# A change to a kernel

A Trainium2 kernel in raw Bass. Each change is traced through the code before it is run; then its result is given, and at the end why.

## The inputs

The reference program's inputs, by name, type and shape:

~~~text
r_x: float32 [1024, 2048]
ids: int32 [1024, 4]
tbl_0: float32 [10000, 4]
tbl_1: float32 [10000, 4]
tbl_2: float32 [1000000, 4]
tbl_3: float32 [1000, 4]
W_top1: float32 [2560, 512]
b_top1: float32 [512]
W_top2: float32 [512, 256]
b_top2: float32 [256]
W_top3: float32 [256, 1]
L0_rec_er_W1: float32 [2048, 2048]
L0_rec_er_b1: float32 [2048]
L0_rec_er_g1: float32 [2048]
L0_rec_er_be1: float32 [2048]
L0_rec_er_W2: float32 [2048, 2048]
L0_rec_er_b2: float32 [2048]
L0_rec_ei_W1: float32 [2048, 2048]
L0_rec_ei_b1: float32 [2048]
L0_rec_ei_g1: float32 [2048]
L0_rec_ei_be1: float32 [2048]
L0_rec_ei_W2: float32 [2048, 2048]
L0_rec_ei_b2: float32 [2048]
L0_rec_Wq_r: float32 [512, 512]
L0_rec_bq_r: float32 [512]
L0_rec_Wq_i: float32 [512, 512]
L0_rec_bq_i: float32 [512]
L0_rec_Wk_r: float32 [512, 512]
L0_rec_bk_r: float32 [512]
L0_rec_Wk_i: float32 [512, 512]
L0_rec_bk_i: float32 [512]
L0_rec_Wv_r: float32 [512, 512]
L0_rec_bv_r: float32 [512]
L0_rec_Wv_i: float32 [512, 512]
L0_rec_bv_i: float32 [512]
L0_rec_Wo_r: float32 [512, 512]
L0_rec_bo_r: float32 [512]
L0_rec_Wo_i: float32 [512, 512]
L0_rec_bo_i: float32 [512]
L0_rec_int_Wr: float32 [4, 512, 512]
L0_rec_int_Wi: float32 [4, 512, 512]
L0_rec_meas_Mr: float32 [512, 512]
L0_rec_meas_Mi: float32 [512, 512]
L0_rec_post_W: float32 [512, 512]
L0_rec_post_b: float32 [512]
L0_rec_post_g: float32 [512]
L0_rec_post_be: float32 [512]
~~~

## The kernel

This version passes the check below. Parts that the changes do not touch are left out, as marked.

~~~python
from contextlib import ExitStack
import numpy as np
import concourse.bass as bass
from concourse import mybir
F32 = mybir.dt.float32
F32R = mybir.dt.float32r
BF16 = mybir.dt.bfloat16
I32 = mybir.dt.int32
ALU = mybir.AluOpType
ACT = mybir.ActivationFunctionType
AX = mybir.AxisListType
P = 128
B = 1024
HID = 2048
D = 512
N = 4
HEADS = 8
HD = D // HEADS
KT = HID // P
KQ = 4
PIECES = KT // KQ
HALF = 512
LN_EPS = 1e-5
ENC_TILES = HID // P
TOP_TILES = D // P
L1_TILES = 2 * ENC_TILES + TOP_TILES
# ... lines 27 to 32 stand in the diff
(LATER_QKV, LATER_INT, LATER_MR, LATER_MI, LATER_POST, LATER_TOP1, LATER_TOP2, LATER_WO,
# ... lines 34 to 57 stand in the diff
        self.s_loaded = [sem(f"s_{c}_loaded") for c in "ri"]
# ... lines 59 to 87 stand in the diff
            return ctx.enter_context(nc.sbuf_tensor(name, shape, dt))
        self.strength = sb("strength", [P, ROW_TILES, N, N])
# ... lines 90 to 101 stand in the diff
            sems.append(ctx.enter_context(nc.semaphore(name)))
            return sems[-1]
        PLACES = 4
# ... lines 105 to 111 stand in the diff
            load_sb = buf("load_sb", [P, PLACES, B])
            with ExitStack() as statistics:
                shift, dev, dev_sum, dev_sq, mean_bc, rstd_bc = (
                    statistics.enter_context(nc.sbuf_tensor(name, [P, B], F32))
                    for name in ("shift", "dev", "dev_sum", "dev_sq", "mean_bc", "rstd_bc"))
            later = buf("later", [P, SPLIT_PLACES, 2, SPLIT_WIDTH], F32R)
            bias = buf("bias_cols", [P, ALL_TILES])
            ln_g = buf("ln_g", [P, 2 * ENC_TILES])
            ln_b = buf("ln_b", [P, 2 * ENC_TILES])
# ... lines 121 to 132 stand in the diff
        w_rounded = sem("w_rounded")
        w_split = sem("w_split")
        piece_used = sem("piece_used")
        loaded = [sem(f"loaded{j}") for j in range(PLACES)]
# ... lines 137 to 143 stand in the diff
        ln_step = sem("ln_step")
        part_means = sem("part_means")
# ... lines 146 to 165 left out
        def _(sp):
# ... lines 167 to 174 left out
            def load(source, j, before):
                if not (isinstance(before, int) and before == 0):
                    sp.wait_ge(load_used[j], before)
                sp.dma_start(load_sb[:, j, :], source).then_inc(loaded[j], 16)
# ... lines 179 to 247 left out
            def split(tile, first=False):
                for q in range(PIECES):
                    pool.wait_ge(w_loaded[q], 16 * (tile + 1))
                    if not first:
                        pool.wait_ge(piece_used, PIECES * (tile - 1) + q + 1)
                    pool.tensor_tensor(w[0][:, q, :], w_stage[:, q, :], zeros[:], ALU.add) \
                        .then_inc(w_rounded, 1)
                    pool.wait_ge(w_rounded, PIECES * tile + q + 1)
                    pool.tensor_tensor(w[1][:, q, :], w_stage[:, q, :], w[0][:, q, :].bitcast(F32),
                                       ALU.subtract).then_inc(w_split, 1)
# ... lines 258 to 408 left out
        def _(dve):
# ... lines 410 to 489 left out
            with dve.Fori(0, SPLITS // SPLIT_PLACES) as i:
                for c in range(SPLIT_PLACES):
                    dve.wait_ge(later_rounded, SPLIT_PLACES * i + c + 1)
                    dve.tensor_tensor(later[:, c, 1, :], load_sb[:, c, :], later[:, c, 0, :].bitcast(F32),
# ... lines 494 to 509 stand in the diff
        def sem(name):
# ... lines 511 to 533 stand in the diff
        bank_full = sem("bank_full")
# ... lines 535 to 545 left out
        same_row_set = sem("same_row_set")
# ... lines 547 to 553 stand in the diff
        FILLS = 4 * DK + 2 * SETS
# ... lines 555 to 561 stand in the diff
                sp.sem_inc(o_stored[j], 16)
            def store_o(tile):
                for h in range(HEADS):
                    sp.wait_ge(o_out, 2 + HEADS * tile + h + 1)
                    sp.dma_start(scr["o"][tile, h], o_sb[:, h % OUTS, :, :].rearrange("p n b -> p (n b)")) \
                        .then_inc(o_stored[h % OUTS], 16)
            with sp.Fori(0, ROW_TILES - 1) as tile:
                for c in range(2):
# ... lines 570 to 578 stand in the diff
            pool.memset(ident[:], 0.0).then_inc(consts_set, 1)
            pool.memset(spread_t[:], 0.0).then_inc(consts_set, 1)
# ... lines 581 to 587 stand in the diff
                        out=strength[:, tile, n, :], out_offset=None, in_=t[f"tbl_{n}"],
# ... lines 589 to 593 left out
        def _(pe):
            def fill_bank(tile, x, products):
                pe.wait_ge(bank_read, FILLS * tile + x + 1)
# ... lines 597 to 599 left out
                last.then_inc(bank_full, 1)
# ... lines 601 to 662 left out
            pe.sem_inc(bank_full, FILLS)
# ... lines 664 to 669 left out
        @block.scalar
# ... lines 671 to 677 stand in the diff
            def read_qk(tile, et, m):
                act.wait_ge(bank_full, FILLS * (tile + 1) + 4 * et + m + 1)
                if m == 0:
                    act.wait_ge(scores_done, HEADS * tile + 2 * et + 2)
                imag, par = m // 2, et % 2
                here = slice(imag * HD, (imag + 1) * HD)
# ... lines 684 to 703 left out
            def read_o(tile, h):
                act.wait_ge(o_done, 4 + HEADS * tile + h + 1)
                act.wait_ge(o_stored[h % OUTS], 16 * (HEADS // OUTS * tile + h // OUTS + 1))
                act.activation(o_sb[:, h % OUTS, :, :].rearrange("p n (g b) -> p g n b", b=GR),
                               ps_o[h % 2].rearrange("p (g n b) -> p g n b", n=N, b=GR), ACT.Identity,
                               bias=v_bias[:, h:h + 1]).then_inc(o_out, 1)
# ... lines 710 to 735 left out
        def _(dve):
# ... lines 737 to 792 left out
            def turn(tile, pair):
                dve.wait_ge(o_done, HEADS * tile + 2 * pair + 2)
# ... lines 795 to 800 left out
            def attend(tile, more):
                for h in range(HEADS):
                    keep_own_row(tile, h)
                magnitudes(tile)
# ... lines 805 to 810 stand in the diff
                    for pair in range(2 * half, 2 * half + 2):
# ... lines 812 to 814 left out
            split_s(0, 1)
# ... lines 816 to 823 stand in the diff
                      for part in ("hi", "lo")]
        self.stage = ctx.enter_context(nc.sbuf_tensor("int_stage", [P, 2, KH, 2, EH], F32))
        self.matrix_stage = self.stage[:].rearrange("p j k m e -> p (j k m e)")
        self.rounded = ctx.enter_context(nc.semaphore("int_rounded"))
        self.loaded = [ctx.enter_context(nc.semaphore(f"int_loaded{kh}")) for kh in range(2)]
        self.split = [ctx.enter_context(nc.semaphore(f"int_split{kh}")) for kh in range(2)]
        self.state_loaded = [ctx.enter_context(nc.semaphore(f"int_state_loaded{n}")) for n in range(N)]
        self.state_ready = ctx.enter_context(nc.semaphore("int_state_ready"))
    def load(self, eng, source, n, kh):
        if n:
            eng.wait_ge(self.split[kh], n)
        eng.dma_start(self.stage[:, kh, :, :, :].rearrange("p k m e -> p (k m e)"),
                      source[n, :, kh * KH * D:(kh + 1) * KH * D]).then_inc(self.loaded[kh], 16)
    def load_split(self, eng, later, n):
        for m in range(2):
            for x in range(2):
                eng.dma_start(self.parts[x][:, n, :, 1 + m, :].bitcast(F32),
                              later[LATER_INT + 2 * n + m, :, x * SPLIT_WIDTH:(x + 1) * SPLIT_WIDTH]
                              .rearrange("p (k e) -> p k e", k=DK)).then_inc(self.state_loaded[n], 16)
    def negate(self, act, n):
        act.wait_ge(self.state_loaded[n], 64)
        for x in range(2):
            last = act.activation(self.parts[x][:, n, :, 0, :], self.parts[x][:, n, :, 2, :].bitcast(F32),
                                  ACT.Copy, scale=-1.0)
        last.then_inc(self.state_ready, 1)
    def round(self, act, n):
        for kh in range(2):
            hi = self.parts[0][:, n, KH * kh:KH * (kh + 1), :, :]
            act.wait_ge(self.loaded[kh], 16 * (n + 1))
            act.activation(hi[:, :, 1:3, :], self.stage[:, kh, :, :, :], ACT.Copy)
            act.activation(hi[:, :, 0, :], self.stage[:, kh, :, 1, :], ACT.Copy, scale=-1.0) \
                .then_inc(self.rounded, 1)
    def low(self, eng, n, kh):
        hi, lo = (x[:, n, KH * kh:KH * (kh + 1), :, :] for x in self.parts)
        eng.wait_ge(self.rounded, 2 * n + kh + 1)
        eng.tensor_tensor(lo[:, :, 1:3, :], self.stage[:, kh, :, :, :], hi[:, :, 1:3, :].bitcast(F32),
                          ALU.subtract)
        eng.tensor_tensor(lo[:, :, 0, :], hi[:, :, 2, :].bitcast(F32), self.stage[:, kh, :, 1, :],
                          ALU.subtract).then_inc(self.split[kh], 1)
def load_later_matrix(eng, later, at, parts, done):
    for h in range(2):
        for x in range(2):
            eng.dma_start(parts[x][:, KH * h:KH * (h + 1), :].rearrange("p k e -> p (k e)").bitcast(F32),
                          later[at + h, :, x * SPLIT_WIDTH:(x + 1) * SPLIT_WIDTH]).then_inc(done, 16)
# ... lines 868 to 874 stand in the diff
        places = [x[:, at:at + self.PLACES * DK * D].rearrange("p (w k e) -> p w k e", w=self.PLACES, k=DK)
# ... lines 876 to 923 stand in the diff
            for kh in range(2):
                int_w.load(pool, t["int_w"], 0, kh)
            for n in range(N):
                for kh in range(2):
                    int_w.low(pool, n, kh)
                    if n + 1 < N:
# ... lines 930 to 945 stand in the diff
                    dve.wait_ge(attn_rounded, FILLS * tile + DK * c + et + 1)
# ... lines 947 to 955 stand in the diff
                    split_o(tile + 1, c)
# ... lines 957 to 959 left out
        def _(pe):
            pe.sem_inc(bank_read, FILLS)
            with pe.Fori(0, ROW_TILES) as tile:
                for c in range(2):
                    pe.wait_ge(wo_loaded[c], 64)
                    pe.wait_ge(o_split, 2 * tile + c + 1)
                    for et in range(DK):
                        pe.wait_ge(bank_read, FILLS * tile + DK * c + et + 1)
                        n = 0
# ... lines 969 to 975 stand in the diff
        @block.scalar
# ... lines 977 to 983 stand in the diff
                    for et in range(KH * kh, KH * (kh + 1)):
                        x = DK * c + et
                        act.wait_ge(bank_full, FILLS * (tile + 1) + x + 1)
                        act.activation(attn_sb[:, kh, 0, et % KH, :], banks[:, x, :], ACT.Identity,
                                       bias=wo_bias[:, c, et:et + 1]).then_inc(attn_rounded, 1)
                    act.wait_ge(attn_rounded, FILLS * tile + DK * c + KH * (kh + 1))
                    act.wait_ge(bank_read, FILLS * (tile + 1) + DK * c + KH * (kh + 1))
                    act.dma_start(scr["attn"][tile, c, kh],
                                  attn_sb[:, kh, :, :, :].rearrange("p a k x -> p (a k x)").bitcast(F32)) \
                        .then_inc(attn_stored[kh], 16)
            for n in range(N):
                for c in range(2):
                    project(n, c)
                int_w.round(act, n)
# ... lines 998 to 1050 stand in the diff
                  for i in range(2)]
        sup_t = [meas.sup_t,
                 [a[:].rearrange("p s a k x -> p (s a k x)")[:, i * 2 * DK * HALF:(i + 1) * 2 * DK * HALF]
                  .rearrange("p (c k x) -> p c k x", c=2, k=DK) for i in range(2)]]
        amp_t = [meas.amp, [x[:, 0, :, :] for x in sup_t[0]]]
        z_t = [[x[:, 1, :, :] for x in sup_t[0]], [x[:, 0, :, :] for x in sup_t[1]]]
        h1_t = [[x[:, 1, :, :] for x in sup_t[1]], meas.amp]
        h2 = y[:, 0:2, :]
        y_out = y_sum[0:1, :]
        TOP2_WIDTH = D // 2
        MR, MI, NEG_MI = meas.MR, meas.MI, meas.NEG_MI
# ... lines 1062 to 1068 stand in the diff
        ri_out = sem("ri_out")
        mag2_done = sem("mag2_done")
# ... lines 1071 to 1086 left out
        tiny_set = sem("tiny_set")
# ... lines 1088 to 1123 left out
        NORM_GROUPS = (slice(0, 4), slice(4, 6), slice(6, 7), slice(7, 8))
# ... lines 1125 to 1156 left out
        def rows(h):
            return slice(h * HALF, (h + 1) * HALF)
        block = ctx.enter_context(nc.Block())
        ROOT_SCALE = float(2 ** 15)
        COS_SCALE = 4.0 / ROOT_SCALE ** 2
        TINY = 1e-26
# ... lines 1163 to 1186 stand in the diff
                load_a(tile, tile)
                store(tile - BEHIND, tile - BEHIND, 0)
            for tile in range(BEHIND):
                load_a(tile + ROW_TILES, tile)
# ... lines 1191 to 1195 left out
            def stored(u):
                sp.wait_ge(sup_stored, 16 * (u + 2))
            def load_tile(tile):
                sp.dma_start(places[tile % 2], scr["sup"][tile].rearrange("c p e -> p c e")) \
# ... lines 1200 to 1249 left out
            sp.wait_ge(y_stored, 16)
        @block.gpsimd
# ... lines 1252 to 1263 stand in the diff
                pool.wait_ge(part_done, N * TURN + n + 1)
                int_w.load_split(pool, scr["later"], n)
        @block.tensor
        def _(pe):
            def chunk_of_state(u, j, x, n):
                c, kh = x // 2, x % 2
                cols = slice(1, 3) if c == 0 else slice(0, 2)
# ... lines 1271 to 1313 left out
            def turn(tile):
# ... lines 1315 to 1321 left out
                    pe.wait_ge(sup_split, at - 1)
                out_bank = turn_bank(tile)
# ... lines 1324 to 1330 stand in the diff
            turn(2)
            turn(3)
# ... lines 1333 to 1356 left out
            def measure(n, m):
                real, imag = ([x[:, c, :, :] for x in sup_t[n // DK]] for c in range(2))
                terms = [(m_real, real), (m_neg, imag)] if m else [(m_imag, real), (m_real, imag)]
# ... lines 1360 to 1422 left out
        def _(act):
            act.sem_inc(ri_out, 4)
# ... lines 1425 to 1430 stand in the diff
                act.activation(s_raw[:, j, :, :].rearrange("p i j -> p (i j)"), flat, ACT.Copy)
                act.activation(s_scaled[:, j, :, :].rearrange("p i j -> p (i j)"), flat, ACT.Copy,
                               scale=1.0 / COS_SCALE).then_inc(s_ready, 1)
            def read(u, j, pairs=range(2)):
                for pair in pairs:
                    states = slice(2 * pair, 2 * pair + 2)
                    act.wait_ge(part_done, N * u + 2 * (pair + 1))
# ... lines 1438 to 1444 left out
            def roots(u):
                act.wait_ge(mag2_done, u + 1)
                act.activation(root, mag2_flat, ACT.Abs_reciprocal_sqrt, scale=ROOT_SCALE ** 2,
                               bias=tiny[:]).then_inc(root_done, 1)
# ... lines 1449 to 1494 left out
            def square_tile(tile):
# ... lines 1496 to 1498 left out
                act.activation(unread[:], places[tile % 2].rearrange("p c e -> p (c e)"), ACT.Square,
                               accum_out=norm[:, tile:tile + 1]).then_inc(tile_squared, 1)
# ... lines 1501 to 1507 stand in the diff
                if tile < 2:
                    act.wait_ge(tile_loaded[tile % 2], 16 * 3)
                act.activation(places[tile % 2], places[tile % 2], ACT.Copy,
                               scale=norm[:, tile:tile + 1]).then_inc(scaled, 1)
# ... lines 1512 to 1520 left out
            def amp_root(n):
                part = m_sq[:, n % 2, 0, :]
# ... lines 1523 to 1539 left out
                act.dma_start(places[tile % 2], scr["sup"][tile].rearrange("c p e -> p c e")) \
# ... lines 1541 to 1646 left out
        def _(dve):
# ... lines 1648 to 1712 left out
            def iteration(u, j):
                products(u)
                magnitudes(u + 1)
                cosines(u)
# ... lines 1717 to 1722 stand in the diff
                for j in range(2):
# ... lines 1724 to 1730 left out
            def invert(group):
                dve.wait_ge(norm_done, group + 1)
                cols_of_group = norm[:, NORM_GROUPS[group]]
                dve.reciprocal(cols_of_group, cols_of_group).then_inc(inverted, 1)
            def low_tile(tile):
                dve.wait_ge(sup_rounded, at_turn(tile) + 1)
                hi, lo = turned_parts(tile)
# ... lines 1738 to 1856 left out
def build(nc, t, out):
    scr = {"u": nc.dram_tensor("u_scratch", [ALL_TILES, P, B], F32, kind="Internal").ap(),
           "h": nc.dram_tensor("h_scratch", [2 * ENC_TILES, P, B], F32, kind="Internal").ap()}
    scr["o"] = nc.dram_tensor("o_scratch", [ROW_TILES, HEADS, P, NB], F32, kind="Internal").ap()
    scr["attn"] = nc.dram_tensor("attn_scratch", [ROW_TILES, 2, 2, P, 2 * KH * NB], F32, kind="Internal").ap()
    scr["later"] = nc.dram_tensor("later_scratch", [SPLITS, P, 2 * SPLIT_WIDTH], F32, kind="Internal").ap()
# ... lines 1863 to 1878 stand in the diff
        return np.concatenate([v.reshape(-1, P).T for v in vectors], axis=1)
    def lhs_tiles(*mats):
        m = np.concatenate(mats, axis=1)
        return m.reshape(m.shape[0] // P, P, -1, P).transpose(2, 1, 0, 3).reshape(-1, P, m.shape[0])
# ... lines 1883 to 1886 left out
    int_w = np.stack([f[e + w].reshape(N, 2, EH, DK, P) for w in ("int_Wr", "int_Wi")]) \
        .transpose(2, 1, 5, 4, 0, 3)
    later = np.concatenate(
# ... lines 1890 to 1926 left out
~~~

## The check

Each version is built for the chip and then run in the instruction-level simulator with its race detector on. The run must end, and the outputs must be finite and agree with the reference within bounds. A version can fail by a data race, a semaphore race, a deadlock, NaN or inf, wrong values, a read of memory that it has not written, or a refusal by the build. The simulator fills memory that was never written with NaN and refuses most reads of bytes that still belong to an earlier tile.

## Change 1, to the kernel above

~~~diff
--- before.py
+++ after.py
@@ -27,6 +27,7 @@
 ALL_TILES = L1_TILES + 2 * ENC_TILES
 JOBS = 4
 PARTS = ((0, 0), (0, 1), (1, 0))
+PAIRS = ((0, 1), (0, 2), (0, 3), (1, 2), (1, 3), (2, 3))
 SPLIT_PLACES = 3
 SPLIT_PER_PAIR = 2 * SPLIT_PLACES
 SPLIT_WIDTH = 1024
@@ -34,24 +35,17 @@
  SPLITS) = 0, 12, 20, 22, 24, 26, 28, 29, 33
 SETS = 4
 GROUPS = 16
+GR = P // GROUPS
+TOKENS = 4 * GR
+SUBS = GROUPS // SETS
+NB = N * P
 ROW_TILES = B // P
 DK = D // P
-class AttentionInputs:
-    PLACE = (0, 4, 1, 5, 2, 3)
-    FREED_BY = (0, 0, 1, 1, 2, 3)
+KH = DK // 2
+EH = D // 2
+class Links:
+    O_PLACES = 4
     def __init__(self, ctx, nc):
-        def sb(name, shape, dt=F32):
-            return ctx.enter_context(nc.sbuf_tensor(name, shape, dt))
-        self.mats = sb("qkv", [P, 6, 2, DK, D], F32R)
-        self.q_cat = sb("q_cat", [P, 2, 2, GROUPS, P // GROUPS * N])
-        self.spread_t = sb("spread_t", [P, 2, 2, SETS, GROUPS // SETS, P // GROUPS * N])
-        si = [sb(f"si_{part}", [P, DK, SETS, P], F32R) for part in ("hi", "lo")]
-        self.k_both = sb("k_both", [P, 2, 2, 2, GROUPS, P // GROUPS * N])
-        self.v_sb = sb("v_sb", [P, SETS, HEADS, 2, HD])
-        self.s_stage = [sb(f"s{c}_stage", [P, DK, N, P]) for c in "ri"]
-        sr = [sb(f"sr_{part}", [P, DK, SETS, P], F32R) for part in ("hi", "lo")]
-        self.s = [sr, si]
-    def set_semaphores(self, ctx, nc):
         def sem(name):
             return ctx.enter_context(nc.semaphore(name))
         self.mat_loaded = [sem(f"mat_loaded{m}") for m in range(6)]
@@ -59,29 +53,90 @@
         self.s_rounded = sem("s_rounded")
         self.s_split = sem("s_split")
         self.u_stored = [sem(f"u_stored{j}") for j in range(2)]
+        self.o_stored = [sem(f"o_stored{j}") for j in range(self.O_PLACES)]
+        self.wo_loaded = [sem(f"wo_loaded{c}") for c in range(2)]
+        self.o_loaded = [sem(f"o_loaded{c}") for c in range(2)]
+        self.o_rounded = sem("o_rounded")
+        self.o_split = sem("o_split")
+        self.attn_stored = [sem(f"attn_stored{j}") for j in range(2)]
+        self.a_loaded = [sem(f"a_loaded{x}") for x in range(4)]
+class AttentionBuffers:
+    PLACE = (4, 5, 2, 3, 0, 1)
+    FREED_BY = (0, 1, 2, 3, 0, 1)
+    def __init__(self, ctx, nc, links):
+        def sb(name, shape, dt=F32):
+            return ctx.enter_context(nc.sbuf_tensor(name, shape, dt))
+        self.links = links
+        self.v_sb = sb("v_sb", [P, SETS, HEADS, 2, HD])
+        self.k_both = sb("k_both", [P, 2, 2, 2, GROUPS, TOKENS])
+        self.s_stage = [sb(f"s{c}_stage", [P, DK, N, P]) for c in "ri"]
+        sr = [sb(f"sr_{part}", [P, DK, SETS, P], F32R) for part in ("hi", "lo")]
+        self.q_cat = sb("q_cat", [P, 2, 2, GROUPS, TOKENS])
+        self.masked = sb("masked", [P, SETS, 2 * N, GR])
+        self.scores = sb("scores", [P, HEADS, SETS, 2, N])
+        self.mag = sb("mag", [P, HEADS * SETS, N])
+        self.top = sb("top", [P, HEADS * SETS])
+        self.total = sb("total", [P, HEADS * SETS])
+        self.same_row = sb("same_row", [P, GR])
+        self.mag_eps = sb("mag_eps", [P, 1])
+        sb("attention_gap", [P, 56])
+        self.mats = sb("qkv", [P, 6, 2, DK, D], F32R)
+        si = [sb(f"si_{part}", [P, DK, SETS, P], F32R) for part in ("hi", "lo")]
+        self.spread_t = sb("spread_t", [P, 2, 2, SETS, SUBS, TOKENS])
+        self.o_sb = sb("o_sb", [P, links.O_PLACES, N, P])
+        self.spread = sb("spread", [P, HEADS // 2, SETS, N, GR])
+        self.ident = sb("ident", [P, P])
+        self.s = [sr, si]
     def part(self, x, m):
         return self.mats[:, self.PLACE[m], x]
     def load_mat(self, eng, scr, m):
         load_later_matrix(eng, scr["later"], LATER_QKV + 2 * m, [self.part(x, m) for x in range(2)],
-                          self.mat_loaded[m])
+                          self.links.mat_loaded[m])
     def load_s(self, eng, scr, tile, c, ks=range(DK)):
         source = scr["u"][L1_TILES + ENC_TILES * c:L1_TILES + ENC_TILES * (c + 1)] \
             .rearrange("(n k) p (t b) -> t p k n b", k=DK, b=P)
         for k in ks:
-            eng.dma_start(self.s_stage[c][:, k, :, :], source[tile, :, k, :, :]).then_inc(self.s_loaded[c], 16)
+            eng.dma_start(self.s_stage[c][:, k, :, :], source[tile, :, k, :, :]) \
+                .then_inc(self.links.s_loaded[c], 16)
     def split_s(self, dve, tile, c):
-        GR = P // GROUPS
         for k in range(DK):
             stage_k = self.s_stage[c][:, k, :, :].rearrange("p n (g b) -> p g n b", b=GR)
             hi_k = self.s[c][0][:, k, :, :].rearrange("p s (u n b) -> p (s u) n b", n=N, b=GR)
-            dve.tensor_copy(hi_k, stage_k).then_inc(self.s_rounded, 1)
+            dve.tensor_copy(hi_k, stage_k).then_inc(self.links.s_rounded, 1)
         for k in range(DK):
             stage_k = self.s_stage[c][:, k, :, :].rearrange("p n (g b) -> p g n b", b=GR)
             hi_k = self.s[c][0][:, k, :, :].rearrange("p s (u n b) -> p (s u) n b", n=N, b=GR)
             lo_k = self.s[c][1][:, k, :, :].rearrange("p s (u n b) -> p (s u) n b", n=N, b=GR)
-            dve.wait_ge(self.s_rounded, DK * (2 * tile + c) + k + 1)
+            dve.wait_ge(self.links.s_rounded, DK * (2 * tile + c) + k + 1)
             last = dve.tensor_tensor(lo_k, stage_k, hi_k.bitcast(F32), ALU.subtract)
-        last.then_inc(self.s_split, 1)
+        last.then_inc(self.links.s_split, 1)
+class ProjectionBuffers:
+    def __init__(self, ctx, nc, links):
+        def sb(name, shape, dt=F32):
+            return ctx.enter_context(nc.sbuf_tensor(name, shape, dt))
+        self.links = links
+        sb("projection_gap", [P, (76864 + 2 * 16384 - 106496) // 4])
+        self.o_stage = sb("o_stage", [P, 2, DK, NB])
+        o_r = sb("o_r", [P, 2, DK, NB], F32R)
+        self.wo = sb("wo", [P, 2, 2, DK, D], F32R)
+        o_i = sb("o_i", [P, 2, DK, NB], F32R)
+        self.o = [o_r, o_i]
+        self.attn_sb = sb("attn_sb", [P, 2, 2, KH, NB], F32R)
+    def load_o(self, eng, scr, tile, c):
+        for a in range(2):
+            eng.dma_start(self.o_stage[a * HD:(a + 1) * HD, c, :, :],
+                          scr["o"][tile, a::2, c * HD:(c + 1) * HD, :].rearrange("k d x -> d k x")) \
+                .then_inc(self.links.o_loaded[c], 16)
+    def load_wo(self, eng, scr, c):
+        load_later_matrix(eng, scr["later"], LATER_WO + 2 * c, [self.wo[:, c, x] for x in range(2)],
+                          self.links.wo_loaded[c])
+    def split_o(self, dve, tile, c):
+        hi, lo = (self.o[c][:, x] for x in range(2))
+        dve.wait_ge(self.links.o_loaded[c], 32 * (tile + 1))
+        dve.tensor_copy(hi, self.o_stage[:, c, :, :]).then_inc(self.links.o_rounded, 1)
+        dve.wait_ge(self.links.o_rounded, 2 * tile + c + 1)
+        dve.tensor_tensor(lo, self.o_stage[:, c, :, :], hi.bitcast(F32), ALU.subtract) \
+            .then_inc(self.links.o_split, 1)
 class AttentionConstants:
     def __init__(self, ctx, nc):
         def sb(name, shape, dt=F32):
@@ -90,12 +145,14 @@
         self.qk_bias = sb("qk_bias", [P, 5, DK])
         self.v_bias = sb("v_bias", [P, HEADS])
         self.ids = sb("ids", [P, ROW_TILES, N], I32)
+        self.wo_bias = sb("wo_bias", [P, 2, DK])
         self.loaded = ctx.enter_context(nc.semaphore("a_consts_loaded"))
     def load(self, eng, t):
         eng.dma_start(self.qk_bias[:, 0:4, :], t["qk_bias"]).then_inc(self.loaded, 16)
         eng.dma_start(self.v_bias[:], t["v_bias"]).then_inc(self.loaded, 16)
         eng.dma_start(self.ids[:], t["ids"]).then_inc(self.loaded, 16)
-def encoders_phase(nc, t, scr, att_ctx, att_consts):
+        eng.dma_start(self.wo_bias[:], t["wo_bias"]).then_inc(self.loaded, 16)
+def encoders_phase(nc, t, scr, att_ctx, att_consts, links):
     with ExitStack() as ctx:
         sems = []
         def sem(name):
@@ -105,7 +162,6 @@
         with ExitStack() as buffers:
             def buf(name, shape, dt=F32):
                 return buffers.enter_context(nc.sbuf_tensor(name, shape, dt))
-            mov = [buf("mov_hi", [P, KT, B], F32R), buf("mov_lo", [P, KT, B], F32R)]
             w_stage = buf("w_stage", [P, PIECES, KQ * P])
             w = [buf("w_hi", [P, PIECES, KQ * P], F32R), buf("w_lo", [P, PIECES, KQ * P], F32R)]
             out_sb = buf("out_sb", [P, 2, B])
@@ -121,12 +177,12 @@
             averager = buf("averager", [P, P])
             eps = buf("eps", [P, 1])
             zeros = buf("zeros", [P, KQ * P])
+            mov = [buf("mov_hi", [P, KT, B], F32R), buf("mov_lo", [P, KT, B], F32R)]
         gelu_sb = load_sb[:, 2:4, :]
-        att = AttentionInputs(att_ctx, nc)
+        att = AttentionBuffers(att_ctx, nc, links)
         ps = ctx.enter_context(nc.psum_tensor("ps", [P, 2, B], F32))
         ps_mean = ctx.enter_context(nc.psum_tensor("ps_mean", [P, B], F32))
         ps_var = ctx.enter_context(nc.psum_tensor("ps_var", [P, B], F32))
-        att.set_semaphores(att_ctx, nc)
         consts_loaded = sem("consts_loaded")
         consts_set = sem("consts_set")
         w_loaded = [sem(f"w_loaded{q}") for q in range(PIECES)]
@@ -137,7 +193,7 @@
         load_used = [sem(f"load_used{j}") for j in range(PLACES)]
         hi_filled = sem("hi_filled")
         tile_out = sem("tile_out")
-        stored = att.u_stored
+        stored = links.u_stored
         centred = sem("centred")
         squared = sem("squared")
         tile_summed = sem("tile_summed")
@@ -494,16 +550,12 @@
                                       ALU.subtract).then_inc(later_split, 1)
             for c in range(SPLIT_PLACES):
                 dve.wait_ge(later_stored[c], 16 * (SPLITS // SPLIT_PLACES + 1))
-            dve.wait_ge(att.s_loaded[0], 16 * DK)
+            dve.wait_ge(links.s_loaded[0], 16 * DK)
             att.split_s(dve, 0, 0)
     return sorted(x.num for x in sems), att
-GR = P // GROUPS
-TOKENS = 4 * GR
-SUBS = GROUPS // SETS
-NB = N * P
 SCALE = float(HD) ** -0.5
 MAG_EPS = 1e-8
-def attention_phase(nc, t, scr, consts, att, used_sems):
+def attention_phase(nc, t, scr, consts, att, links, proj, used_sems):
     with ExitStack() as ctx:
         def sb(name, shape, dt=F32):
             return ctx.enter_context(nc.sbuf_tensor(name, shape, dt))
@@ -511,23 +563,15 @@
             return ctx.enter_context(nc.semaphore(name))
         strength, qk_bias, v_bias, ids = consts.strength, consts.qk_bias, consts.v_bias, consts.ids
         s, q_cat, k_both, v_sb, spread_t = att.s, att.q_cat, att.k_both, att.v_sb, att.spread_t
-        masked = sb("masked", [P, SETS, 2 * N, GR])
-        scores = sb("scores", [P, HEADS, SETS, 2, N])
-        mag = sb("mag", [P, HEADS * SETS, N])
-        top = sb("top", [P, HEADS * SETS])
-        total = sb("total", [P, HEADS * SETS])
-        spread = sb("spread", [P, HEADS // 2, SETS, N, GR])
-        OUTS = 4
-        o_sb = sb("o_sb", [P, OUTS, N, P])
-        same_row = sb("same_row", [P, GR])
-        ident = sb("ident", [P, P])
-        mag_eps = sb("mag_eps", [P, 1])
+        masked, scores, mag, top, total = att.masked, att.scores, att.mag, att.top, att.total
+        spread, o_sb, same_row, ident, mag_eps = att.spread, att.o_sb, att.same_row, att.ident, att.mag_eps
+        OUTS = links.O_PLACES
         banks = ctx.enter_context(nc.psum_tensor("banks", [P, 4, HALF], F32))
         ps_x = ctx.enter_context(nc.psum_tensor("ps_x", [P, 4, HALF], F32))
         ps_scores = ps_x[:, 0, 0:SETS * 2 * TOKENS]
         ps_o = [ps_x[:, 2, :], ps_x[:, 3, :]]
-        consts_loaded, mat_loaded = consts.loaded, att.mat_loaded
-        s_loaded, s_split = att.s_loaded, att.s_split
+        consts_loaded, mat_loaded = consts.loaded, links.mat_loaded
+        s_loaded, s_split, o_stored = links.s_loaded, links.s_split, links.o_stored
         consts_set = sem("a_consts_set")
         bias_negated = sem("bias_negated")
         gathered = sem("gathered")
@@ -547,7 +591,6 @@
         turned = sem("turned")
         o_done = sem("o_done")
         o_out = sem("o_out")
-        o_stored = [sem(f"o_stored{j}") for j in range(OUTS)]
         block = ctx.enter_context(nc.Block())
         BANKS = 4
         QK_PLACES = 2 * 2
@@ -555,7 +598,7 @@
         @block.sync
         def _(sp):
             for j in range(2):
-                sp.wait_ge(att.u_stored[j], 16 * (ALL_TILES // 2))
+                sp.wait_ge(links.u_stored[j], 16 * (ALL_TILES // 2))
             att.load_s(sp, scr, 0, 1, ks=range(DK - 1, DK))
             sp.sem_clear(range(used_sems[0], used_sems[-1] + 1))
             for j in range(OUTS):
@@ -570,9 +613,13 @@
                     sp.wait_ge(s_split, 2 * tile + c + 1)
                     att.load_s(sp, scr, tile + 1, c)
                 store_o(tile)
+            for j in range(OUTS):
+                sp.wait_ge(o_stored[j], 16 * (HEADS // OUTS + 1))
+            sp.wait_ge(bank_full, FILLS * ROW_TILES + 4 * DK)
+            for c in range(2):
+                proj.load_o(sp, scr, 0, c)
+                proj.load_wo(sp, scr, c)
             store_o(ROW_TILES - 1)
-            for j in range(OUTS):
-                sp.wait_ge(o_stored[j], 16 * (HEADS // OUTS * ROW_TILES + 1))
         @block.gpsimd
         def _(pool):
             pool.memset(mag_eps[:], MAG_EPS).then_inc(consts_set, 1)
@@ -581,7 +628,7 @@
             pool.wait_ge(consts_set, 3)
             pool.affine_select(out=ident[:], in_=ident[:], compare_op=ALU.not_equal, fill=1.0,
                                base=0, pattern=[[-1, P]], channel_multiplier=1).then_inc(consts_set, 1)
-            pool.wait_ge(consts_loaded, 48)
+            pool.wait_ge(consts_loaded, 64)
             for tile in range(ROW_TILES):
                 for n in range(N):
                     pool.indirect_dma_start(
@@ -671,7 +718,7 @@
         def _(act):
             act.sem_inc(bank_read, BANKS)
             act.sem_inc(o_out, 2)
-            act.wait_ge(consts_loaded, 48)
+            act.wait_ge(consts_loaded, 64)
             act.mul(qk_bias[:, 4, :], qk_bias[:, 3, :], -1.0).then_inc(bias_negated, 1)
             act.wait_ge(bias_negated, 1)
             act.wait_ge(consts_set, CONSTS)
@@ -805,6 +852,8 @@
                 less_maximum(tile)
                 if more:
                     split_s(tile + 1, 0)
+                else:
+                    proj.split_o(dve, 0, 0)
                 weights(tile)
                 for half in range(2):
                     spread_weights(tile, half)
@@ -816,8 +865,6 @@
             with dve.Fori(0, ROW_TILES - 1) as tile:
                 attend(tile, True)
             attend(ROW_TILES - 1, False)
-EH = D // 2
-KH = DK // 2
 class InterferenceWeights:
     def __init__(self, ctx, nc):
         self.parts = [ctx.enter_context(nc.sbuf_tensor(f"int_{part}", [P, N, DK, 3, EH], F32R))
@@ -868,7 +915,7 @@
 class MeasurementInputs:
     PLACES = 4
     MR, MI, NEG_MI, AMP = range(PLACES)
-    def __init__(self, ctx, nc, int_w):
+    def __init__(self, int_w):
         flat = [x[:].rearrange("p n k m e -> p (n k m e)") for x in int_w.parts]
         at = 2 * DK * HALF
         self.sup_t = [x[:, 0:at].rearrange("p (c k x) -> p c k x", c=2, k=DK) for x in flat]
@@ -876,48 +923,80 @@
                   for x in flat]
         self.wts = places
         self.amp = [x[:, self.AMP] for x in places]
-        self.ident = ctx.enter_context(nc.sbuf_tensor("m_ident", [P, P], F32))
-        self.eps = ctx.enter_context(nc.sbuf_tensor("m_eps", [P, 1], F32))
-def output_projection_phase(nc, t, scr, int_w):
-    with ExitStack() as ctx:
+class FinishBuffers:
+    CHUNKS = 4
+    def __init__(self, ctx, nc, links, int_w):
         def sb(name, shape, dt=F32):
             return ctx.enter_context(nc.sbuf_tensor(name, shape, dt))
+        self.links = links
+        self.sup = sb("sup", [P, 2, EH])
+        self.s_raw = sb("s_raw", [P, 2, N, N])
+        self.s_scaled = sb("s_scaled", [P, 2, N, N])
+        self.tiny = sb("tiny", [P, 1])
+        self.unity = sb("unity", [P, 1])
+        self.norm = sb("norm", [P, ROW_TILES])
+        self.w3 = sb("w3", [P, 2])
+        self.cols = sb("top_cols", [P, 3 * DK + 2])
+        self.eps_ln = sb("top_eps", [P, 1])
+        self.eps = sb("m_eps", [P, 1])
+        self.ident = sb("m_ident", [P, P])
+        sb("finish_gap", [P, 16])
+        self.a = sb("a_parts", [P, self.CHUNKS, 2, KH, NB], F32R)
+        self.a_flat = self.a[:].rearrange("p s a k x -> p (s a k x)").bitcast(F32)
+        self.ri = sb("ri", [P, 2, N, 2, EH])
+        self.unread = sb("unread", [P, 2 * D])
+        self.averager = sb("top_averager", [P, P])
+        with ExitStack() as units:
+            def unit_sb(name, shape, dt=F32):
+                return units.enter_context(nc.sbuf_tensor(name, shape, dt))
+            self.unit = unit_sb("unit", [P, N, 2, EH])
+            self.sq = unit_sb("ri_squares", [P, N, 2, EH])
+            self.mag2 = unit_sb("mag2", [P, N, EH])
+            self.prod = unit_sb("prod", [P, len(PAIRS), 2, EH])
+            self.zero = unit_sb("zero", [P, N, EH], BF16)
+            with ExitStack() as pair_terms:
+                self.terms = pair_terms.enter_context(nc.sbuf_tensor("f_terms", [P, N - 1, N, EH], F32))
+            self.zeros = unit_sb("pair_zeros", [P, len(PAIRS), EH], BF16)[:]
+            unit_sb("f_terms_rest", [P, (N - 1) * N * EH - len(PAIRS) * EH // 2])
+        self.post_w = [sb(f"post_{part}", [P, DK, D], F32R) for part in ("hi", "lo")]
+        self.y = sb("y", [P, DK, B])
+        self.y_sum = sb("y_sum", [P, B])
+        self.x_part = sb("x_part", [P, 2, HALF])
+        self.ln_std = sb("ln_std", [P, 2, HALF])
+    def load_chunk(self, eng, scr, tile, x):
+        eng.dma_start(self.a_flat[:, x * DK * D:(x + 1) * DK * D], scr["attn"][tile, x // 2, x % 2]) \
+            .then_inc(self.links.a_loaded[x], 16)
+def output_projection_phase(nc, t, scr, int_w, consts, links, proj, finish):
+    with ExitStack() as ctx:
         def sem(name):
             return ctx.enter_context(nc.semaphore(name))
         SLOTS = 2
-        wts = [sb("wo_hi", [P, 2, DK, D], F32R), sb("wo_lo", [P, 2, DK, D], F32R)]
-        o_stage = sb("o_stage", [P, 2, DK, NB])
-        o = [sb("o_hi", [P, 2, DK, NB], F32R), sb("o_lo", [P, 2, DK, NB], F32R)]
-        attn_sb = sb("attn_sb", [P, SLOTS, 2, KH, NB], F32R)
-        wo_bias = sb("wo_bias", [P, 2, DK])
+        attn_sb, wo_bias = proj.attn_sb, consts.wo_bias
         banks = ctx.enter_context(nc.psum_tensor("wo_banks", [P, 2 * DK, NB], F32))
-        bias_loaded = sem("wo_bias_loaded")
-        wo_loaded = [sem(f"wo_loaded{c}") for c in range(2)]
-        o_loaded = [sem(f"o_loaded{c}") for c in range(2)]
-        o_rounded = sem("o_rounded")
-        o_split = sem("o_split")
+        wo_loaded, o_split, attn_stored = links.wo_loaded, links.o_split, links.attn_stored
         bank_full = sem("wo_bank_full")
         attn_rounded = sem("attn_rounded")
         bank_read = sem("wo_bank_read")
-        attn_stored = [sem(f"attn_stored{j}") for j in range(SLOTS)]
         block = ctx.enter_context(nc.Block())
         FILLS = 2 * DK
+        def wait_attention_stored(eng):
+            for j in range(links.O_PLACES):
+                eng.wait_ge(links.o_stored[j], 16 * (HEADS // links.O_PLACES * ROW_TILES + 1))
         @block.sync
         def _(sp):
-            sp.dma_start(wo_bias[:], t["wo_bias"]).then_inc(bias_loaded, 16)
-            def load(tile, c, first=False):
-                if not first:
-                    sp.wait_ge(o_split, 2 * (tile - 1) + c + 1)
-                for a in range(2):
-                    sp.dma_start(o_stage[a * HD:(a + 1) * HD, c, :, :],
-                                 scr["o"][tile, a::2, c * HD:(c + 1) * HD, :].rearrange("k d x -> d k x")) \
-                        .then_inc(o_loaded[c], 16)
-            for c in range(2):
-                load(0, c, first=True)
-                load_later_matrix(sp, scr["later"], LATER_WO + 2 * c, [w[:, c, :, :] for w in wts], wo_loaded[c])
+            wait_attention_stored(sp)
             with sp.Fori(1, ROW_TILES) as tile:
                 for c in range(2):
-                    load(tile, c)
+                    sp.wait_ge(o_split, 2 * (tile - 1) + c + 1)
+                    proj.load_o(sp, scr, tile, c)
+            for kh in range(2):
+                sp.wait_ge(attn_stored[kh], 16 * 3)
+            sp.wait_ge(o_split, 2 * ROW_TILES)
+            for x in range(2):
+                finish.load_chunk(sp, scr, 0, x)
+            sp.wait_ge(bank_full, FILLS * ROW_TILES + DK)
+            for x in range(2, 4):
+                finish.load_chunk(sp, scr, 0, x)
         @block.gpsimd
         def _(pool):
             pool.wait_ge(o_split, 1)
@@ -930,16 +1009,10 @@
                         int_w.load(pool, t["int_w"], n + 1, kh)
         @block.vector
         def _(dve):
-            def split(stage, parts, rounded, done, count):
-                dve.tensor_copy(parts[0], stage).then_inc(rounded, 1)
-                dve.wait_ge(rounded, count)
-                dve.tensor_tensor(parts[1], stage, parts[0].bitcast(F32), ALU.subtract).then_inc(done, 1)
             dve.sem_inc(bank_full, FILLS)
             def split_o(tile, c):
-                dve.wait_ge(o_loaded[c], 32 * (tile + 1))
                 dve.wait_ge(bank_full, FILLS * tile + DK * (c + 1))
-                split(o_stage[:, c, :, :], [x[:, c, :, :] for x in o], o_rounded, o_split,
-                      2 * tile + c + 1)
+                proj.split_o(dve, tile, c)
             def low_attn(tile, c):
                 for et in range(DK):
                     hi, lo = (attn_sb[:, et // KH, part, et % KH, :] for part in range(2))
@@ -947,9 +1020,9 @@
                     dve.scalar_tensor_tensor(lo, banks[:, DK * c + et, :], wo_bias[:, c, et:et + 1],
                                              hi.bitcast(F32), ALU.add, ALU.subtract) \
                         .then_inc(bank_read, 1)
-            for c in range(2):
-                split_o(0, c)
-            dve.wait_ge(bias_loaded, 16)
+            split_o(0, 1)
+            wait_attention_stored(dve)
+            dve.wait_ge(consts.loaded, 64)
             with dve.Fori(0, ROW_TILES - 1) as tile:
                 for c in range(2):
                     low_attn(tile, c)
@@ -969,7 +1042,7 @@
                         for k in range(DK):
                             for wp, op in PARTS:
                                 last = pe.matmul(banks[:, DK * c + et, :],
-                                                 wts[wp][:, c, k, et * P:(et + 1) * P], o[op][:, c, k, :],
+                                                 proj.wo[:, c, wp, k, et * P:(et + 1) * P], proj.o[c][:, op, k, :],
                                                  start=n == 0, stop=n == 3 * DK - 1)
                                 n += 1
                         last.then_inc(bank_full, 1)
@@ -977,7 +1050,8 @@
         def _(act):
             for j in range(SLOTS):
                 act.sem_inc(attn_stored[j], 16)
-            act.wait_ge(bias_loaded, 16)
+            act.wait_ge(consts.loaded, 64)
+            wait_attention_stored(act)
             def project(tile, c):
                 for kh in range(2):
                     act.wait_ge(attn_stored[kh], 16 * (2 * tile + c + 1))
@@ -998,53 +1072,25 @@
             with act.Fori(N, ROW_TILES) as tile:
                 for c in range(2):
                     project(tile, c)
-            for j in range(SLOTS):
-                act.wait_ge(attn_stored[j], 16 * (2 * ROW_TILES + 1))
-PAIRS = ((0, 1), (0, 2), (0, 3), (1, 2), (1, 3), (2, 3))
-def interference_and_top_phase(nc, t, scr, strength, out, int_w, meas):
+def interference_and_top_phase(nc, t, scr, strength, out, int_w, meas, links, finish):
     with ExitStack() as ctx:
-        def sb(name, shape, dt=F32):
-            return ctx.enter_context(nc.sbuf_tensor(name, shape, dt))
         def sem(name):
             return ctx.enter_context(nc.semaphore(name))
-        CHUNKS = 4
-        a = sb("a_parts", [P, CHUNKS, 2, KH, NB], F32R)
-        ri = sb("ri", [P, 2, N, 2, EH])
-        sup = sb("sup", [P, 2, EH])
-        s_raw = sb("s_raw", [P, 2, N, N])
-        s_scaled = sb("s_scaled", [P, 2, N, N])
-        tiny = sb("tiny", [P, 1])
-        unity = sb("unity", [P, 1])
-        norm = sb("norm", [P, ROW_TILES])
-        unread = sb("unread", [P, 2 * D])
-        w3 = sb("w3", [P, 2])
-        cols = sb("top_cols", [P, 3 * DK + 2])
-        eps_ln = sb("top_eps", [P, 1])
-        averager = sb("top_averager", [P, P])
-        with ExitStack() as units:
-            def unit_sb(name, shape, dt=F32):
-                return units.enter_context(nc.sbuf_tensor(name, shape, dt))
-            unit = unit_sb("unit", [P, N, 2, EH])
-            sq = unit_sb("ri_squares", [P, N, 2, EH])
-            mag2 = unit_sb("mag2", [P, N, EH])
-            prod = unit_sb("prod", [P, len(PAIRS), 2, EH])
-            zero = unit_sb("zero", [P, N, EH], BF16)
-            with ExitStack() as pair_terms:
-                terms = pair_terms.enter_context(nc.sbuf_tensor("f_terms", [P, N - 1, N, EH], F32))
-            zeros = unit_sb("pair_zeros", [P, len(PAIRS), EH], BF16)[:]
-            unit_sb("f_terms_rest", [P, (N - 1) * N * EH - len(PAIRS) * EH // 2])
+        CHUNKS = finish.CHUNKS
+        a, a_flat, ri, sup, s_raw, s_scaled = (finish.a, finish.a_flat, finish.ri, finish.sup, finish.s_raw,
+                                               finish.s_scaled)
+        tiny, unity, norm, unread, w3, cols = (finish.tiny, finish.unity, finish.norm, finish.unread, finish.w3,
+                                               finish.cols)
+        eps_ln, averager = finish.eps_ln, finish.averager
+        unit, sq, mag2, prod, zero, terms, zeros = (finish.unit, finish.sq, finish.mag2, finish.prod, finish.zero,
+                                                    finish.terms, finish.zeros)
+        post_w, y, y_sum, x_part, ln_std = (finish.post_w, finish.y, finish.y_sum, finish.x_part, finish.ln_std)
         root = sq[:].rearrange("p n c e -> p (n c e)")[:, 0:N * EH]
         newton = sq[:].rearrange("p n c e -> p (n c e)")[:, N * EH:]
         mag2_flat = mag2[:].rearrange("p n e -> p (n e)")
         cos = prod[:, :, 0, :]
         weighted = prod[:, 0:N, :, :]
         f = terms[:, 0, :, :]
-        post_w = [sb(f"post_{part}", [P, DK, D], F32R) for part in ("hi", "lo")]
-        y = sb("y", [P, DK, B])
-        y_sum = sb("y_sum", [P, B])
-        x_part = sb("x_part", [P, 2, HALF])
-        ln_std = sb("ln_std", [P, 2, HALF])
-        a_flat = a[:].rearrange("p s a k x -> p (s a k x)").bitcast(F32)
         m_sq = ri[:, 0, :, :, :].rearrange("p n c e -> p (n c e)").rearrange("p (n c x) -> p n c x", n=2, c=2)
         ln_sq = ri[:, 1, :, :, :].rearrange("p n c e -> p (n c e)").rearrange("p (n c x) -> p n c x", n=2, c=2)
         places = [int_w.matrix_stage[:, i * 2 * D:(i + 1) * 2 * D].rearrange("p (c e) -> p c e", c=2)
@@ -1062,7 +1108,7 @@
         top1_w = [x[:, MR] for x in meas.wts]
         top2_w = [x[:, MI, :, 0:TOP2_WIDTH] for x in meas.wts]
         banks = ctx.enter_context(nc.psum_tensor("ri_banks", [P, 2, N, 2, EH], F32))
-        a_loaded = [sem(f"a_loaded{x}") for x in range(CHUNKS)]
+        a_loaded = links.a_loaded
         chunk_used = sem("chunk_used")
         part_done = sem("part_done")
         s_ready = sem("s_ready")
@@ -1163,24 +1209,25 @@
         UNITS = 2 * ROW_TILES
         LAST = UNITS - 1
         TURN = ROW_TILES - 1
+        def wait_projection_stored(eng):
+            for j in range(2):
+                eng.wait_ge(links.attn_stored[j], 16 * (2 * ROW_TILES + 1))
         @block.sync
         def _(sp):
-            def load_a(u, tile, first=False):
+            def load_a(u, tile):
                 for x in range(CHUNKS):
-                    if not first:
-                        if x < CHUNKS - 1:
-                            sp.wait_ge(chunk_used, (CHUNKS - 1) * (u - 1) + x + 1)
-                        else:
-                            sp.wait_ge(part_done, N * u)
-                    sp.dma_start(a_flat[:, x * DK * D:(x + 1) * DK * D], scr["attn"][tile, x // 2, x % 2]) \
-                        .then_inc(a_loaded[x], 16)
+                    if x < CHUNKS - 1:
+                        sp.wait_ge(chunk_used, (CHUNKS - 1) * (u - 1) + x + 1)
+                    else:
+                        sp.wait_ge(part_done, N * u)
+                    finish.load_chunk(sp, scr, tile, x)
             def store(u, tile, half):
                 sp.wait_ge(sup_done, u + 2)
                 sp.dma_start(scr["sup"][tile, :, :, half * EH:(half + 1) * EH].rearrange("c p e -> p c e"),
                              sup[:]).then_inc(sup_stored, 16)
             BEHIND = 3
             sp.sem_inc(sup_stored, 16)
-            load_a(0, 0, first=True)
+            wait_projection_stored(sp)
             for tile in range(1, BEHIND):
                 load_a(tile, tile)
             with sp.Fori(BEHIND, ROW_TILES) as tile:
@@ -1252,12 +1299,12 @@
         def _(pool):
             pool.memset(tiny[:], TINY).then_inc(tiny_set, 1)
             pool.memset(unity[:], COS_SCALE).then_inc(tiny_set, 1)
-            pool.memset(meas.eps[:], MAG_EPS).then_inc(tiny_set, 1)
-            pool.memset(meas.ident[:], 0.0).then_inc(tiny_set, 1)
+            pool.memset(finish.eps[:], MAG_EPS).then_inc(tiny_set, 1)
+            pool.memset(finish.ident[:], 0.0).then_inc(tiny_set, 1)
             pool.memset(averager[:], 1.0 / P).then_inc(tiny_set, 1)
             pool.memset(eps_ln[:], LN_EPS).then_inc(tiny_set, 1)
             pool.wait_ge(tiny_set, 6)
-            pool.affine_select(out=meas.ident[:], in_=meas.ident[:], compare_op=ALU.not_equal,
+            pool.affine_select(out=finish.ident[:], in_=finish.ident[:], compare_op=ALU.not_equal,
                                fill=1.0, base=0, pattern=[[-1, P]], channel_multiplier=1) \
                 .then_inc(tiny_set, 1)
             for n in range(N):
@@ -1324,7 +1371,7 @@
                 for c in range(2):
                     for k in range(DK):
                         last = pe.transpose(out_bank[:, c, k, :],
-                                            places[tile % 2][:, c, k * P:(k + 1) * P], meas.ident[:])
+                                            places[tile % 2][:, c, k * P:(k + 1) * P], finish.ident[:])
                 last.then_inc(turned, 1)
             pe.wait_ge(tiny_set, 7)
             by_state(LAST, 1, states=range(2))
@@ -1425,6 +1472,7 @@
             act.sem_inc(zero_done, 1)
             act.sem_inc(terms_done, 2)
             act.wait_ge(tiny_set, 3)
+            wait_projection_stored(act)
             def strengths(u, tile, j):
                 act.wait_ge(terms_done, u + 1)
                 flat = strength[:, bass.ds(tile, 1), :, :].rearrange("p t i j -> p (t i j)")
@@ -1501,7 +1549,7 @@
             def norms(group):
                 cols_of_group = norm[:, NORM_GROUPS[group]]
                 act.wait_ge(tile_squared, NORM_GROUPS[group].stop)
-                act.activation(cols_of_group, cols_of_group, ACT.Sqrt, bias=meas.eps[:]) \
+                act.activation(cols_of_group, cols_of_group, ACT.Sqrt, bias=finish.eps[:]) \
                     .then_inc(norm_done, 1)
             def scale(tile, group):
                 act.wait_ge(inverted, group + 1)
@@ -1717,6 +1765,7 @@
                 unit_vectors(u + 1, 1 - j)
                 sum_terms(u)
                 weigh_states(u, j)
+            wait_projection_stored(dve)
             magnitudes(0)
             unit_vectors(0, 0)
             with dve.Fori(0, TURN // 2) as i:
@@ -1863,16 +1912,18 @@
     scr["sup"] = nc.dram_tensor("sup_scratch", [ROW_TILES, 2, P, D], F32, kind="Internal").ap()
     with ExitStack() as whole:
         consts = AttentionConstants(whole, nc)
-        strength = consts.strength
+        links = Links(whole, nc)
         with ExitStack() as att_ctx:
-            used_sems, att = encoders_phase(nc, t, scr, att_ctx, consts)
+            used_sems, att = encoders_phase(nc, t, scr, att_ctx, consts, links)
             assert used_sems == list(range(used_sems[0], used_sems[-1] + 1))
-            attention_phase(nc, t, scr, consts, att, used_sems)
-        with ExitStack() as ctx:
-            int_w = InterferenceWeights(ctx, nc)
-            output_projection_phase(nc, t, scr, int_w)
-            meas = MeasurementInputs(ctx, nc, int_w)
-            interference_and_top_phase(nc, t, scr, strength, out, int_w, meas)
+        int_w = InterferenceWeights(whole, nc)
+        with ExitStack() as proj_ctx:
+            proj = ProjectionBuffers(proj_ctx, nc, links)
+            attention_phase(nc, t, scr, consts, att, links, proj, used_sems)
+        finish = FinishBuffers(whole, nc, links, int_w)
+        output_projection_phase(nc, t, scr, int_w, consts, links, proj, finish)
+        meas = MeasurementInputs(int_w)
+        interference_and_top_phase(nc, t, scr, consts.strength, out, int_w, meas, links, finish)
 def _layouts(i):
     f = {k: np.asarray(v) for k, v in i.items()}
     def cols(*vectors):
~~~

### Trace

1. Diff, in order.
 - Constants: `PAIRS`, `GR`, `TOKENS`, `SUBS`, `NB`, `KH`, `EH` move up.
 - `Links` holds the cross-phase semaphores.
 - `AttentionBuffers` has a new SBUF order, `PLACE`, `FREED_BY` and `attention_gap`.
 - `ProjectionBuffers` has `projection_gap`, `o_stage`, `o_r`, `wo`, `o_i`, `attn_sb`.
 - Constants gain `wo_bias`; the load count goes from 48 to 64.
 - Encoder: `mov` is allocated last in `buffers`.
 - Attention: SP prefetches `o` and `wo`; DVE runs `split_o(0, 0)`; the end waits on `o_stored` move to the next phase.
 - `FinishBuffers` is allocated early; `load_chunk` runs from the projection phase; the `attn_stored` waits move to the last phase.
 - `build`: `att_ctx` closes before the attention phase, and `int_w` and `proj` are laid over `att`.

2. Constants count. Four DMAs of 16 give 64. Pool, ACT and the projection's ACT and DVE all wait for 64. Closed by `pool.wait_ge(consts_loaded, 64)` and its likes.

3. Prefetch: does `load_o(0, c)` read stored data? `o_stored[j]` is seeded with 16 and each tile adds 2*16, so tile 0 brings 48 = `16 * (HEADS // OUTS + 1)`. Only one store per slot is in flight, because `read_o` waits for `o_stored` before it refills. The count is sound.

4. Can SP block itself before `store_o(7)`? `bank_full` is seeded with FILLS=24, so `24*8 + 16` means the 16 q/k fills of tile 7. Those come before any `o` of tile 7, since DVE keeps the rows of all heads first. No cycle shows. DVE's `split_o(0, 0)` waits for 32 on `o_loaded[0]`, which SP issues before `store_o(7)`.

5. Later counts.
 - `wo_loaded` gets four DMAs: 64, as PE waits.
 - `wait_attention_stored` waits for 16*(2*8+1)=272: seed 16 plus 16 stores of 16.
 - In the projection, `attn_stored[kh]` at 48 is the seed plus both c of tile 0, which chunks 0..3 read. `o_split` at 16 frees `o_stage`. `bank_full` at 8*8+4 ends the reads of `o_r` for tile 7.
 - Final waits, 16*(2*8+1), agree.

6. Space, bytes per partition after the constants. The overlays are by address, so they need exact sums. The encoder: `w_stage` 8192, `w` 16384, `out_sb` 8192, `load_sb` 16384, `later` 24576 (the statistics, 24576, lie under it): 73728. Then `bias_cols` 68*4=272, `ln_g` 128, `ln_b` 128, `averager` 512, `eps` 4, `zeros` 2048. Rounding each tensor up to 32 bytes: 288+128+128+512+32+2048=3136, so `mov_hi` starts at 76864. That is exactly the constant in `projection_gap`, which confirms the 32-byte rounding.

7. `int_w` takes 2*49152+8192=106496. `projection_gap` is 76864+32768-106496=3136 bytes, so `o_stage` starts at 109632, `o_r` at 126016, `wo` at 142400, `o_i` at 175168, `attn_sb` at 191552, end 207936. `FinishBuffers` by the same rounding: 2048+128+128, `tiny` 32, `unity` 32, `norm` 32, `w3` 32, `top_cols` 64, two eps 64, `m_ident` 512, gap 64 = 3136. `a_parts` starts at 109632, equal to `o_stage`; chunks 0,1 cover `o_stage` and 2,3 cover `o_r`, as the waits in step 5 assume. The rounding is confirmed a second time.

8. `AttentionBuffers`: `v_sb` 16384, `k_both` 16384, `s_stage` 16384, `sr` 16384, `q_cat` 8192: 73728. Then `masked` 1024, `scores` 1024, `mag` 512, `top` 128, `total` 128, `same_row` 32, `mag_eps` 32: 2880. `attention_gap` is 56*4=224. Sum 3104: `mats` starts at 76832, not 76864. The plan needs 3136, that is, 64 floats of gap. Could 64-byte alignment supply the missing 32? Then `bias_cols`, `eps` and the finish scalars would round differently and the two exact matches would fail. So `mats` lies 32 bytes low.

9. Is 32 bytes harmful in the encoder? `mov_hi` is 65536 bytes, four pieces of 16384, so piece q should be place q and `mov_lo` piece 0 place 4. `PLACE` puts m=0 in place 4 with `FREED_BY` 0. At the real address, place 4 starts at 76832+65536=142368, inside the last 32 bytes of `mov_hi` piece 3 (126016..142400), which by the same table is freed by 3. A load released by piece 0 writes eight columns that matmuls of piece 3 still read. Place 0 likewise starts in the last 32 bytes of `zeros` (74816..76864), which Pool reads in `split`. The lines that issue `load_mat` in the encoder are left out, so the exact wait is not visible; the table gives it.

10. The same shift in attention, on printed lines. `si_hi` starts at 76832+98304=175136, while `wo` ends at 175168. The last 32 bytes of `wo` (c=1, x=1, k=3) lie on `si_hi[k=0, set 0, 0:8]`. SP issues `load_wo` after `bank_full` reaches only the q/k fills; the value fills, 16..23 of tile 7, follow on PE. Their operand lines are left out, but the split state `s = [sr, si]` is the natural operand. Nothing orders that DMA against those matmuls: the Trainium skill says engines run in parallel and only semaphores order them, and SP's one wait is for the earlier fills.

11. Remaining limits. The `att` end is 76832+98304+16384+8192+8192+2048+512=210464, plus constants of about 800: below about 208 KiB. The finish end `f_terms` is 210496 plus 800, also below. `averager`, memset by Pool without the stored wait, lies at 162880..163392, clear of `attn_sb`. `wo[:, c, x]` and `o[c][:, op, k]` index correctly. No second fault.

12. Weighing. Semaphore counts and prefetch order hold. The overlay hangs on one start address, and the sum is 32 bytes short, so DMA writes meet PE reads with no wait between them, already in the encoder and again at `wo` over `si_hi`. The forecast is a data race, with wrong values as its visible companion; the doubt is the builder's rounding for that one tensor.

Verdict before the run: it fails with a data race (chance of passing: 30 in 100).

### Result

The version failed with a data race.

~~~text
RaceCondition: Single-core race (core 0)
READ(mov_hi) without proper synchronization with prior op WRITE(qkv) that updates mat_loaded0 to 16, but this READ only waited on mat_loaded0 >= 0. The prior op is SDMA packets on HWDGE queue of SP (qSPDynamicHW) engines 0,1,2,3,4,5,6,7,8,9,10,11,12,13,14,15 (#399 on engine 0).
Prior Instruction I-876 :  SP DMACopy wait:S[piece_used]>=269 out=[dt.float32@qkv_set+16384:[[24576, 128], [1, 1024]]] in=[dt.float32@later_scratch_set:[[2048, 128], [1, 1024]]] queue=qSPDynamicHW mode=Copy oob_is_err=True cce_op=AluOpType.bypass single_packet=False ant_dge_precooked=True  update:S[mat_loaded0]+=16
Current Instruction I-3193 :  PE Matmult out=[dt.float32@ps_set+1536:[[2048, 128], [1, 512]]] in=[dt.float32r@mov_hi_set+15872:[[16384, 128], [1, 512]], dt.float32r@w_hi_set+1920:[[2048, 128], [1, 128]]] start_tensor_calc=False stop_tensor_calc=False tile_size=(128, 128) tile_position=(0, 0) 
~~~

## Trying a fix

Steps 8 and 9 found it. The `qkv` write at element 16384 is place 4, released by `piece_used>=269`, piece 0 of tile 67; `mov_hi+15872` is piece 3's last half. `attention_gap` must supply the missing 32 bytes, which also clears `zeros` and step 10's `wo` over `si_hi`.

~~~diff
--- before.py
+++ after.py
@@ -80,5 +80,5 @@
         self.same_row = sb("same_row", [P, GR])
         self.mag_eps = sb("mag_eps", [P, 1])
-        sb("attention_gap", [P, 56])
+        sb("attention_gap", [P, 64])
         self.mats = sb("qkv", [P, 6, 2, DK, D], F32R)
         si = [sb(f"si_{part}", [P, DK, SETS, P], F32R) for part in ("hi", "lo")]
~~~

With 64 floats the gap is 256 bytes, so `mats` starts at 76864: place 4 meets `mov_lo` exactly, and `wo` ends at 175168, where `si_hi` begins. The attention buffers end at 210496, about 211296 with the constants, below about 208 KiB. No count changes. The remaining risk is a second fault in the moved end waits or in left-out `load_mat` and `memset` lines; the exact sums make a pass likely. Chance of passing: 87 in 100.

The patched version passed the check.

The run confirms that 32 bytes more in front of `mats` clears the race; the patched version was not run on a chip. The patch cures it: place 4 of `mats` no longer shares bytes with piece 3 of `mov_hi`, no wait is added, and the prefetch and overlays stay, for 32 bytes of SBUF per partition. The text before the patch calls the read "piece 3's last half"; it is 512 of that piece's 4096 elements. The clearing of `zeros` and of `wo` over `si_hi` rests on the sums.

## Why change 1 failed

The rule, from the message: a PE read of bytes that a DMA writes needs a wait between the two, or separate bytes. `PLACE` and `FREED_BY` release by whole pieces, so they hold only when both tensors start at one address.

Before the change `mov` came first in `buffers` and `mats` first in `AttentionInputs`, so they did. On a chip the matmul could read bytes that the DMA has already overwritten: the bytes are shared and no semaphore orders the two accesses.

The trace in hindsight. Steps 8 and 9 decided it. Step 9's reliance on the table for an unprinted wait is borne out by `piece_used>=269`; its reading of `zeros` under place 0 was not shown by a run.

Step 10 says "SP's one wait": four `o_stored` waits also stand before `load_wo`, though they concern the stores of tile 0 and do not order the value fills of tile 7. That second overlap rested on left-out operand lines and was not shown by a run; by the sums the patched version lacks it. Step 12's "wrong values" is not shown by the failing run.

To carry over. When a change lays one phase's SBUF tensors over another's and releases them piece by piece, add up both start addresses with padding, gap tensors included, and check that each place covers only bytes whose readers its release waits for. Here that means that the piece boundaries coincide.
